# A change to a kernel

A Trainium2 kernel in Tile. Each change is traced through the code before it is run; then its result is given, and at the end why.

## The inputs

The reference program's inputs, by name, type and shape:

~~~text
x: float32 [4, 512, 288]
cond_1152: float32 [4, 288]
L0_cond_P: float32 [288, 64]
L0_cond_W: float32 [2016, 288]
L0_cond_b: float32 [2016]
L1_cond_W_qkv: float32 [288, 864]
L1_cond_b_qkv: float32 [864]
L1_cond_W_proj: float32 [288, 288]
L1_cond_b_proj: float32 [288]
L1_cond_W_fc1: float32 [288, 1152]
L1_cond_b_fc1: float32 [1152]
L1_cond_W_fc2: float32 [1152, 288]
L1_cond_b_fc2: float32 [288]
L1_cond_W_ada: float32 [288, 1728]
L1_cond_b_ada: float32 [1728]
L2_cond_w_qkv: float32 [288, 864]
L2_cond_b_qkv: float32 [864]
L2_cond_w_proj: float32 [288, 288]
L2_cond_b_proj: float32 [288]
L2_cond_qn_g: float32 [18]
L2_cond_qn_b: float32 [18]
L2_cond_kn_g: float32 [18]
L2_cond_kn_b: float32 [18]
L2_cond_w1: float32 [288, 1152]
L2_cond_b1: float32 [1152]
L2_cond_w2: float32 [1152, 288]
L2_cond_b2: float32 [288]
L2_cond_w_ada: float32 [288, 1728]
L2_cond_b_ada: float32 [1728]
L3_cond_w_adaln: float32 [288, 1728]
L3_cond_b_adaln: float32 [1728]
L3_cond_w_qkv: float32 [288, 864]
L3_cond_b_qkv: float32 [864]
L3_cond_w_proj: float32 [288, 288]
L3_cond_b_proj: float32 [288]
L3_cond_w_gate: float32 [288, 4]
L3_cond_w1: float32 [4, 288, 1152]
L3_cond_b1: float32 [4, 1152]
L3_cond_w2: float32 [4, 1152, 288]
L3_cond_b2: float32 [4, 288]
~~~

## The kernel

This version passes the check below. Parts that the changes do not touch are left out, as marked.

~~~python
import itertools
from contextlib import ExitStack
import concourse.bass as bass
import concourse.tile as tile
from concourse import mybir
from concourse._compat import with_exitstack
from concourse.masks import make_identity
F32 = mybir.dt.float32
AF = mybir.ActivationFunctionType
ALU = mybir.AluOpType
AX = mybir.AxisListType
PSUM = bass.MemoryType.PSUM
# ... lines 13 to 20 stand in the diff
D = 64
NSK = D * (D - 1) // 2
SQUARINGS = 16
ORDER = 10
SCALE = HD ** -0.5
DIAG = 1e-30
@with_exitstack
def cond_seq_kernel(ctx: ExitStack, tc: tile.TileContext, a: dict, out: bass.AP):
# ... lines 29 to 40 left out
    matmul, transpose = InOrder(nc.tensor).matmul, InOrder(nc.tensor).transpose
    dma = nc.sync.dma_start
    ctx.enter_context(nc.allow_non_contiguous_dma(reason="small vectors and padded heads"))
    const = ctx.enter_context(tc.tile_pool(name="const", bufs=1))
    wattn = ctx.enter_context(tc.tile_pool(name="wattn", bufs=2))
# ... lines 46 to 56 stand in the diff
    dma(P_in, a["L0_cond_P"].rearrange("(k p) d -> p k d", p=KP))
    cond = const.tile([B, C], F32, name="cond")
    nc.scalar.dma_start(cond, a["cond_1152"])
    x = []
    for b in range(B):
        xb = const.tile([128, NT, C], F32, name=f"x{b}")
        nc.scalar.dma_start(xb, a["x"][b].rearrange("(p j) c -> p j c", j=NT))
        x.append(xb)
    ident = const.tile([128, 128], F32, name="ident")
    make_identity(nc, ident)
    ones = const.tile([1, 128], F32, name="ones")
    nc.gpsimd.memset(ones, 1.0)
    eps6 = const.tile([128, 1], F32, name="eps6")
# ... lines 70 to 83 stand in the diff
        nc.gpsimd.affine_select(
            out=sumsel[:, g, 4 * g:4 * g + 4], in_=sumsel[:, g, 4 * g:4 * g + 4],
            compare_op=ALU.not_equal, fill=1.0, base=-HD,
            pattern=[[-HS, 4]], channel_multiplier=1,
# ... lines 88 to 149 stand in the diff
    nc.gpsimd.memset(scT[KP:KP + 1, KC - 1, :], 1.0)
    pt = pmm("p_sc")
    for k in range(KC):
        transpose(pt[:KP, k * B:(k + 1) * B], sc[:, k * KP:(k + 1) * KP], ident[:B, :B])
# ... lines 154 to 169 stand in the diff
        X = l0.tile([D, 2 * D], F32, name="X")
        At = l0.tile([D, C], F32, name="At")
        Wt = l0.tile([D, D], F32, name="Wt")
        pt = pmm("p_G")
        for k in range(KC):
            matmul(pt[:D, :D], P_in[:, k, :], P_in[:, k, :], start=(k == 0), stop=(k == KC - 1))
        nc.vector.scalar_tensor_tensor(X[:, :D], ident[:D, :D], DIAG, pt[:D, :D], ALU.mult, ALU.add)
        nc.vector.tensor_copy(X[:, D:], ident[:D, :D])
        pt = pmm("p_At")
        for k in range(KC):
            transpose(pt[:D, k * KP:(k + 1) * KP], P_in[:, k, :], ident[:KP, :KP])
        nc.vector.tensor_copy(Wt, pt[:D, :D])
        nc.scalar.copy(At, pt[:D, :C])
        minus = l0.tile([D, D], F32, name="minus")
        nc.gpsimd.memset(minus, -1.0)
        nc.gpsimd.affine_select(out=minus, in_=minus, compare_op=ALU.is_gt, fill=0.0, base=0,
                                pattern=[[-1, D]], channel_multiplier=1)
# ... lines 187 to 220 left out
        def skew_and_exp():
# ... lines 222 to 237 left out
            pv = pmm("p_v")
# ... lines 239 to 257 left out
            for h in range(2):
                r = slice(h * D, (h + 1) * D)
                nc.gpsimd.affine_select(out=up[r], in_=up[r], compare_op=ALU.is_gt, fill=0.0, base=0,
                                        pattern=[[0, 2], [1, D]], channel_multiplier=-1)
            for _ in range(2 * 20 - 1):
                yield
            pt = pmm("p_up")
# ... lines 265 to 269 left out
            S = l0.tile([128, 4, D], F32, name="S")
# ... lines 271 to 283 left out
            E = S
            for n in range(ORDER, 1, -1):
                p = products(f"p_ser{n}", S, E)
                yield
                E = l0w.tile([128, 4, D], F32, tag="E", name=f"ser{n}")
# ... lines 289 to 291 left out
            for n in range(SQUARINGS):
                p = products(f"p_sq{n}", E, E)
                yield
                E2 = l0w.tile([128, 4, D], F32, tag="E", name=f"sq{n}")
                dve(nc.vector.scalar_tensor_tensor(E2.rearrange("i m j -> i (m j)"), E.rearrange("i m j -> i (m j)"),
                                                   2.0, p, ALU.mult, ALU.add))
                E = E2
                yield
            Eb = l0.tile([D, B, D], F32, name="Eb")
            for b in range(B):
                nc.scalar.copy(Eb[:, b, :], E[(b % 2) * D:(b % 2 + 1) * D, 2 + b // 2, :])
            Rm.append(Eb)
        def modulations():
            md = l0.tile([128, C], F32, name="md")
            nc.gpsimd.memset(md, 0.0)
            was = {}
            def load(n):
                w, bias = (("L1_cond_W_ada", "L1_cond_b_ada"), ("L2_cond_w_ada", "L2_cond_b_ada"),
                           ("L3_cond_w_adaln", "L3_cond_b_adaln"))[n // 2]
                wa = was[n] = l0w.tile([KP + 1, KC, 3 * C], F32, tag="wa", name=f"wa{n}", bufs=2)
                cols = slice(n % 2 * 3 * C, (n % 2 + 1) * 3 * C)
                nc.scalar.dma_start(wa[0:KP], a[w][:, cols].rearrange("(k p) n -> p k n", p=KP))
                nc.scalar.dma_start(wa[KP:KP + 1, KC - 1, :], row(a[bias][cols]))
            for n in range(2):
                load(n)
            yield
# ... lines 318 to 324 stand in the diff
                    for s in range(3):
                        matmul(p[s * 32:s * 32 + B, :C], scT[0:kk(k), k, :],
                                         was[n][0:kk(k), k, s * C:(s + 1) * C], start=(k == 0), stop=(k == KC - 1))
                for s in range(2):
                    q = (2 * half + s) * 32
                    nc.scalar.copy(md[q:q + B], p[s * 32:s * 32 + B, :C])
                nc.scalar.copy(gr[:, half, :], p[64:64 + B, :C])
                dma(grow[(n * B):(n + 1) * B, :], gr[:, half, :])
                yield
                if n + 2 < 6:
                    load(n + 2)
# ... lines 336 to 344 stand in the diff
                yield
        def featT():
# ... lines 347 to 353 stand in the diff
        gram_step(0)
        for i in range(D):
            if i + 1 < D:
                gram_step(i + 1)
            next(main, None)
            sign_step(i)
            next(main, None)
            next(side, None)
            if i == 40:
                WA.append(load_attn(0, "L1_cond_W_qkv", "L1_cond_b_qkv", "L1_cond_W_proj", "L1_cond_b_proj"))
                WM.append(load_mlp(0, "L1_cond_W_fc1", "L1_cond_b_fc1", "L1_cond_W_fc2", "L1_cond_b_fc2"))
        for _ in main:
            pass
        for _ in side:
            pass
        E = Rm[0]
        dg = l0.tile([D, 4], F32, name="dg")
        norm, rnorm, sign4 = (dg[:, n:n + 1] for n in range(3))
        junk = l0.tile([D, D], F32, name="junk")
        nc.vector.scalar_tensor_tensor(junk, Nm, 2.0, ident[:D, :D], ALU.mult, ALU.mult, accum_out=norm)
        nc.vector.reciprocal(rnorm, norm)
        pt = pmm("p_E")
        transpose(pt[:D, :D], X[:, D:], ident[:D, :D])
        Em = l0.tile([D, D], F32, name="Em")
        nc.scalar.copy(Em, pt[:D, :D])
        pt = pmm("p_Q")
        matmul(pt[:D, :C], Em, At, start=True, stop=True)
        nc.vector.tensor_scalar_mul(QT, pt[:D, :C], rnorm)
        pt = pmm("p_U")
# ... lines 383 to 407 left out
    NB, LOOK = 3 * B, 10
    work = ctx.enter_context(tc.tile_pool(name="work", bufs=2))
    def normalize(l, part, b, after=None):
        while after is not None and after not in done:
            yield
        xn = []
        mv = work.tile([128, NT, 2], F32, tag="mv", name=f"mv{l}_{part}_{b}")
        for j in range(NT):
            s6 = work.tile([128, 6], F32, tag="s6", name=f"s6_{l}_{part}_{b}_{j}", bufs=4)
            vector.bn_stats(s6, x[b][:, j, :])
            vector.bn_aggr(mv[:, j, :], s6)
            yield
        r = work.tile([128, 2, NT], F32, tag="rstd", name=f"rstd{l}_{part}_{b}")
        y, t, var = r[:, 0, :], r[:, 1, :], mv[:, :, 1]
        scalar.activation(y, var, AF.Ln, bias=eps6)
        scalar.activation(y, y, AF.Exp, scale=-0.5)
        yield
        vector.scalar_tensor_tensor(t, var, 1e-6, y, ALU.add, ALU.mult)
        vector.tensor_mul(t, t, y)
        vector.tensor_scalar(t, t, -0.5, 1.5, ALU.mult, ALU.add)
# ... lines 428 to 434 stand in the diff
        XN[l, part, b] = xn
    XN, done = {}, set()
# ... lines 437 to 443 stand in the diff
        r = (2 * l + part) * B + b
        matmul(p[:, :C], ident[:6 * B, r:r + 1].to_broadcast([6 * B, 128]), grow, start=True, stop=True)
        t = work.tile([128, C], F32, tag="gate", name=f"gate{l}_{part}_{b}")
        scalar.copy(t, p[:, :C])
        return t
    def add_gated(l, part, b, j, src, g):
# ... lines 450 to 465 stand in the diff
    def mlp_out(l, b, j, gs, w2, b2):
        p = pmm(f"p_y{l}_{b}_{j}")
        for f in range(NF):
            matmul(p[:, :C], gs[f][:, j * 128:(j + 1) * 128], w2[:, f, :], start=(f == 0),
                             stop=(b2 is None and f == NF - 1))
        if b2 is not None:
            matmul(p[:, :C], ones, b2, start=False, stop=True)
        return p[:, :C]
    def preload():
        tc.keep_in_program_order(nc.scalar.preload_act_table_set("natural_log_exp_and_others"))
    def expert(e, pool=None):
# ... lines 477 to 588 stand in the diff
            dma(r, R.pop(n).rearrange("h (q c) -> (h q) c", c=64))
            yield
# ... lines 591 to 604 stand in the diff
            for _ in inverse:
                pass
            gt = gate(l, 0, b)
            yield 0.5
            for j in range(NT):
                p = pmm(f"p_o{n}_{j}")
                for g in range(NG):
                    matmul(p[:, :C], o[g][:, j * 128:(j + 1) * 128], WA[l][2][:, g, :],
                                     start=(g == 0), stop=(g == NG - 1))
                    if g == 1:
                        yield 0.98
                add_gated(l, 0, b, j, p[:, :C], gt)
                if j == NT - 1:
                    done.add(n)
# ... lines 619 to 627 stand in the diff
        def attend(n, fill, total, norms):
            left = 0.0
            for step in range(8 * NG):
                g, s = divmod(step, 8)
# ... lines 632 to 638 stand in the diff
                if s == 8 - 2 and G + 1 < NG * NB:
                    take_maxima(G + 1)
                if s % 2 == 0:
                    give_values()
# ... lines 643 to 652 stand in the diff
                pass
            for _ in norms:
                pass
        def give_values():
            if not ready:
                return
            G, c = ready.pop()
            if c == 0:
                PO[0] = pacc(f"p_av{G}")
            sum_values(G, PO[0], c, E[:2])
            del E[:2]
            if c == NT - 1:
                t = at.tile([128, T], F32, tag="o", name=f"o{G}", bufs=7)
                scalar.copy(t, PO[0])
                n, g = divmod(G, NG)
                O[n].append(t)
                if g == 0:
                    R[n] = scratch.tile([H, T], F32, tag="sd", name=f"sd{n}")
                dma(R[n][4 * g:4 * g + 4, :], t.rearrange("(h r) c -> h r c", r=HS)[:, HD])
        def weave(gens, order):
            for c in order:
                if c != ".":
                    next(gens["LI".index(c) if len(gens) > 1 else 0], None)
                yield
        def until_none(gen):
            for cost in gen:
# ... lines 679 to 723 stand in the diff
                WM.append(load_mlp(1, "L2_cond_w1", "L2_cond_b1", "L2_cond_w2", "L2_cond_b2"))
            if n == 2 * B:
                WM.append(expert(0))
        give_values()
        for _ in finish(NB - 1, invert(NB - 1)):
            pass
# ... lines 730 to 740 stand in the diff
        p = pacc("p_logit")
# ... lines 742 to 750 stand in the diff
        nc.vector.tensor_reduce(mx, lg, AX.X, ALU.max)
        ex = pool.tile([128, n16, NE], F32, name="ex")
        nc.vector.tensor_sub(ex, lg, mx.to_broadcast([128, n16, NE]))
        nc.scalar.activation(ex, ex, AF.Exp)
        rank = pool.tile([128, n16, NE], F32, name="rank")
        for e in range(NE):
            nc.gpsimd.memset(rank[:, :, e:e + 1], float(NE - 1 - e))
        cmp = pool.tile([128, n16, 1], F32, name="cmp")
        for i in range(NE):
            for e in range(i + 1, NE):
                nc.vector.tensor_tensor(cmp, lg[:, :, i:i + 1], lg[:, :, e:e + 1], ALU.is_ge)
                nc.vector.tensor_sub(rank[:, :, i:i + 1], rank[:, :, i:i + 1], cmp)
                nc.vector.tensor_add(rank[:, :, e:e + 1], rank[:, :, e:e + 1], cmp)
        cw = pool.tile([128, n16, NE], F32, name="cw")
        nc.vector.scalar_tensor_tensor(cw.rearrange("p n e -> p (n e)"), rank.rearrange("p n e -> p (n e)"),
                                       1.5, ex.rearrange("p n e -> p (n e)"), ALU.is_lt, ALU.mult)
        tot = pool.tile([128, n16, 1], F32, name="tot")
        nc.vector.tensor_reduce(tot, cw, AX.X, ALU.add)
        nc.vector.reciprocal(tot, tot)
        nc.vector.tensor_mul(cw, cw, tot.to_broadcast([128, n16, NE]))
        acc = []
        for b in range(B):
            p = pmm(f"p_cw{b}")
            for j in range(NT):
                transpose(p[:NE, j * 128:(j + 1) * 128], cw[:, b * NT + j, :], ident)
            cwT = pool2.tile([NE, T], F32, tag="cwT", name=f"cwT{b}")
            nc.scalar.copy(cwT, p[:NE, :])
            t = pool.tile([128, NT, C], F32, name=f"acc{b}")
            for j in range(NT):
                p = pmm(f"p_b2{b}_{j}")
                matmul(p[:, :C], cwT[:, j * 128:(j + 1) * 128], b2e, start=True, stop=True)
                nc.scalar.copy(t[:, j, :], p[:, :C])
# ... lines 783 to 794 stand in the diff
                                                   cw[:, n, e:e + 1], acc[b][:, j, :], ALU.mult, ALU.add)
                    if gt is not None:
                        add_gated(l, 1, b, j, acc[b][:, j, :], gt)
                if gt is not None:
                    dma(out[b].rearrange("(p j) c -> p j c", j=NT), x[b])
_INS = ['x', 'cond_1152', 'L0_cond_P', 'L0_cond_W', 'L0_cond_b',
        'L1_cond_W_qkv', 'L1_cond_b_qkv', 'L1_cond_W_proj', 'L1_cond_b_proj', 'L1_cond_W_fc1', 'L1_cond_b_fc1',
        'L1_cond_W_fc2', 'L1_cond_b_fc2', 'L1_cond_W_ada', 'L1_cond_b_ada',
        'L2_cond_w_qkv', 'L2_cond_b_qkv', 'L2_cond_w_proj', 'L2_cond_b_proj', 'L2_cond_qn_g', 'L2_cond_qn_b',
        'L2_cond_kn_g', 'L2_cond_kn_b', 'L2_cond_w1', 'L2_cond_b1', 'L2_cond_w2', 'L2_cond_b2', 'L2_cond_w_ada',
        'L2_cond_b_ada',
        'L3_cond_w_adaln', 'L3_cond_b_adaln', 'L3_cond_w_qkv', 'L3_cond_b_qkv', 'L3_cond_w_proj',
        'L3_cond_b_proj', 'L3_cond_w_gate', 'L3_cond_w1', 'L3_cond_b1', 'L3_cond_w2', 'L3_cond_b2']
_OUTS = [((4, 512, 288), 'float32')]
def kernel(**inputs):
# ... lines 810 to 812 left out
    from concourse import mybir as _mybir
    from concourse.bass_utils import run_bass_kernel_spmd as _run
# ... lines 815 to 821 left out
    for i, (shape, dtype) in enumerate(_OUTS):
        dt = _mybir.dt.from_np(_np.dtype(dtype))
        outs.append(nc.dram_tensor(f"out_{i}_dram", shape, dt, kind="ExternalOutput").ap())
# ... lines 825 to 828 left out
~~~

## The check

Each version is built for the chip and then run in the instruction-level simulator with its race detector on. The run must end, and the outputs must be finite and agree with the reference within bounds. A version can fail by a data race, a semaphore race, a deadlock, NaN or inf, wrong values, a read of memory that it has not written, or a refusal by the build. The simulator fills memory that was never written with NaN and refuses most reads of bytes that still belong to an earlier tile. Tile gives a tile its slot at its first write; tiles of one tag take their slots in the order in which the code first writes them, while other ready work may be reordered; a deadlock over slots is found when the kernel is built.

## Change 1, to the kernel above

~~~diff
--- before.py
+++ after.py
@@ -13,8 +13,14 @@
 B, T, C = 4, 512, 288
 NT = 4
 KC, KP = 3, 96
+KW, TAIL, STRIPS = 2, 32, 3
 H, HD, HS = 16, 18, 32
+VS = HD + 1
 NG = 4
+HP = 7
+QP = HP * HD
+QK = 2 * C
+NQ = -(-QK // QP)
 FF = 1152
 NF = FF // 128
 NE = 4
@@ -46,11 +52,11 @@
     wmlp = ctx.enter_context(tc.tile_pool(name="wmlp", bufs=1))
     ps = ctx.enter_context(tc.tile_pool(name="ps", bufs=2, space=PSUM))
     def pmm(name):
-        return ps.tile([128, 512], F32, tag="mm", name=name)
+        return ps.tile([128, 512], F32, tag="mm", name=name, bufs=3)
     def pbig(name):
         return ps.tile([128, 2, 512], F32, tag="big", name=name)
     def pacc(name):
-        return ps.tile([128, 512], F32, tag="acc", name=name)
+        return ps.tile([128, 512], F32, tag="acc", name=name, bufs=1)
     def row(v):
         return v.rearrange("(o n) -> o n", o=1)
     P_in = const.tile([KP, KC, D], F32, name="P_in")
@@ -70,14 +76,6 @@
     nc.gpsimd.memset(eps6, 1e-6)
     eps5 = const.tile([128, 1], F32, name="eps5")
     nc.gpsimd.memset(eps5, 1e-5)
-    bcast = const.tile([H, NG, 128], F32, name="bcast")
-    nc.gpsimd.memset(bcast, 0.0)
-    nc.gpsimd.affine_select(
-        out=bcast.rearrange("m g (h r) -> m g h r", r=HS),
-        in_=bcast.rearrange("m g (h r) -> m g h r", r=HS),
-        compare_op=ALU.not_equal, fill=1.0, base=0,
-        pattern=[[-4, NG], [-1, 4], [0, HS]], channel_multiplier=1,
-    )
     sumsel = const.tile([128, NG, H], F32, name="sumsel")
     nc.gpsimd.memset(sumsel, 0.0)
     for g in range(NG):
@@ -88,62 +86,88 @@
         )
     ones18 = const.tile([128, 1], F32, name="ones18")
     nc.vector.tensor_reduce(ones18, sumsel[:, 0, 0:4], AX.X, ALU.add)
-    def head_mask(t, width, val):
-        nc.gpsimd.memset(t, val)
-        for base, mult in ((0, 1), (HD - 1, -1)):
-            nc.gpsimd.affine_select(
-                out=t, in_=t, compare_op=ALU.is_ge, fill=0.0, base=base,
-                pattern=[[-mult * HS, 4], [0, width]], channel_multiplier=mult,
-            )
-    varsel = const.tile([128, 4, HS], F32, name="varsel")
-    head_mask(varsel, HS, 1.0 / HD)
-    def feat_tile(pool, name):
-        t = pool.tile([KP + 1, KC, T], F32, name=name)
-        nc.gpsimd.memset(t[KP:KP + 1, KC - 1, :], 1.0)
-        return t
-    hT = [feat_tile(const, f"hT{i}") for i in range(2)]
+    varsel = const.tile([QP, HP, HD], F32, name="varsel")
+    nc.gpsimd.memset(varsel, 1.0 / HD)
+    for base, mult in ((0, 1), (HD - 1, -1)):
+        nc.gpsimd.affine_select(
+            out=varsel, in_=varsel, compare_op=ALU.is_ge, fill=0.0, base=base,
+            pattern=[[-mult * HD, HP], [0, HD]], channel_multiplier=mult,
+        )
+    hT = [const.tile([128, KW + 1, T], F32, name=f"hT{i}") for i in range(2)]
     def kk(k):
         return KP + 1 if k == KC - 1 else KP
-    def mm_c(o, lhs, rhs):
-        for k in range(KC):
-            matmul(o, lhs(k, kk(k)), rhs(k, kk(k)), start=(k == 0), stop=(k == KC - 1))
+    def strip(i):
+        return slice(i * TAIL, (i + 1) * TAIL)
     WA, WM = [], []
     def load(t, src):
         tc.keep_in_program_order(dma(t, src))
+    def load_features(t, src):
+        load(t[:, 0:KW, :], src[0:KW * 128].rearrange("(k p) n -> p k n", p=128))
+        for i in range(STRIPS):
+            load(t[strip(i), KW, :], src[KW * 128:])
     def load_attn(l, w_qkv, b_qkv, w_proj, b_proj):
         w_qkv, b_qkv, w_proj, b_proj = a[w_qkv], a[b_qkv], a[w_proj], a[b_proj]
-        wqk = wattn.tile([KP + 1, KC, 2, H, HS], F32, tag="wqk", name=f"wqk{l}")
-        nc.gpsimd.memset(wqk.rearrange("p k s h r -> p (k s h r)"), 0.0)
-        nc.gpsimd.memset(wqk[KP:KP + 1, KC - 1, 1, :, HD:HD + 1], 1.0)
-        wv = wattn.tile([KP + 1, KC, C], F32, tag="wv", name=f"wv{l}")
+        wqk = wattn.tile([128, KW + 1, QK], F32, tag="wqk", name=f"wqk{l}")
+        load_features(wqk, w_qkv[:, 0:QK])
+        wv = wattn.tile([128, KW + 1, C], F32, tag="wv", name=f"wv{l}")
+        load_features(wv, w_qkv[:, QK:])
+        brow = wattn.tile([1, QK], F32, tag="brow", name=f"brow{l}", bufs=1)
+        load(brow, row(b_qkv[0:QK]))
+        bv = wattn.tile([128, NG, HS], F32, tag="bv", name=f"bv{l}", bufs=1)
+        nc.gpsimd.memset(bv, 0.0)
         wp = wattn.tile([128, NG, C], F32, tag="wp", name=f"wp{l}")
         nc.gpsimd.memset(wp, 0.0)
-        for s in range(2):
-            cols = slice(s * C, (s + 1) * C)
-            for k in range(KC):
-                load(wqk[0:KP, k, s, :, 0:HD],
-                     w_qkv[k * KP:(k + 1) * KP, cols].rearrange("p (h d) -> p h d", d=HD))
-            load(wqk[KP:KP + 1, KC - 1, s, :, 0:HD], row(b_qkv[cols]).rearrange("o (h d) -> o h d", d=HD))
-        load(wv[0:KP], w_qkv[:, 2 * C:3 * C].rearrange("(k p) n -> p k n", p=KP))
-        load(wv[KP:KP + 1, KC - 1, :], row(b_qkv[2 * C:3 * C]))
         w4 = w_proj.rearrange("(g h d) n -> h d g n", g=NG, d=HD)
+        b4 = b_qkv[QK:].rearrange("(g h d o) -> h d g o", g=NG, d=HD, o=1)
         for h in range(4):
             load(wp[h * HS:h * HS + HD], w4[h])
+            load(bv[h * HS:h * HS + HD, :, HD:HD + 1], b4[h])
         load(wp[HD:HD + 1, 0, :], row(b_proj))
-        return wqk, wv, wp
+        return wqk, wv, wp, brow, bv
+    def to_columns(name, r):
+        p = pmm(f"p_{name}")
+        for m in range(NQ):
+            w = min(QP, QK - m * QP)
+            matmul(p[0:w, m:m + 1], r[:, m * QP:m * QP + w], ones[:, 0:1], start=True, stop=True)
+        t = const.tile([QP, NQ], F32, name=name)
+        scalar.copy(t[:, 0:NQ - 1], p[0:QP, 0:NQ - 1])
+        scalar.copy(t[0:w, NQ - 1:NQ], p[0:w, NQ - 1:NQ])
+        return t
+    def prepare_attn(l):
+        wqk, wv, wp, brow, bv = WA[l]
+        parts = wqk[:, 0:KW, :], wqk[0:STRIPS * TAIL, KW:, :]
+        if l == 1:
+            for i, t in enumerate([w.rearrange("p k (h d) -> p (k h) d", d=HD) for w in parts]
+                                  + [brow.rearrange("p (h d) -> p h d", d=HD)]):
+                m = wattn.tile([t.shape[0], t.shape[1], 1], F32, tag=f"wmean{i}", name=f"wmean{i}", bufs=1)
+                nc.vector.tensor_reduce(m, t, AX.X, ALU.add)
+                nc.gpsimd.tensor_scalar_mul(m, m, -1.0 / HD)
+                nc.gpsimd.tensor_add(t, t, m.to_broadcast(list(t.shape)))
+        else:
+            for t in (*(w[:, :, 0:C] for w in parts), brow[:, 0:C]):
+                nc.gpsimd.tensor_scalar_mul(t, t, SCALE)
+    def prepare_attn2(l):
+        wqk, wv, wp, brow, bv = WA[l]
+        p = pmm(f"p_bv{l}")
+        for g in range(NG):
+            matmul(p[0:HS, :C], bv[:, g, :], wp[:, g, :], start=(g == 0), stop=(g == NG - 1))
+        vector.tensor_add(wp[0:HS, 0, :], wp[0:HS, 0, :], p[0:HS, :C])
+        QB[l] = to_columns(f"qkb{l}", brow)
+    QB = {}
     def load_mlp(l, w1, b1, w2, b2=None, pool=None):
         w1, b1, w2 = (a[v] if isinstance(v, str) else v for v in (w1, b1, w2))
         pool = pool or wmlp
-        t1 = pool.tile([KP + 1, KC, FF], F32, tag="w1", name=f"w1_{l}")
-        load(t1[0:KP], w1.rearrange("(k p) n -> p k n", p=KP))
-        load(t1[KP:KP + 1, KC - 1, :], row(b1))
+        t1 = pool.tile([128, KW + 1, FF], F32, tag="w1", name=f"w1_{l}")
+        load_features(t1, w1)
+        t4 = pool.tile([128, NF], F32, tag="b1", name=f"b1_{l}")
+        load(t4, b1.rearrange("(f p) -> p f", p=128))
         t2 = pool.tile([128, NF, C], F32, tag="w2", name=f"w2_{l}")
         load(t2, w2.rearrange("(f p) n -> p f n", p=128))
         if b2 is None:
-            return t1, t2, None
+            return t1, t2, None, t4
         t3 = pool.tile([1, C], F32, tag="b2", name=f"b2_{l}")
         load(t3, row(a[b2]))
-        return t1, t2, t3
+        return t1, t2, t3, t4
     sc = const.tile([B, C], F32, name="sc")
     nc.scalar.activation(sc, cond, AF.Silu)
     scT = const.tile([KP + 1, KC, B], F32, name="scT")
@@ -154,16 +178,15 @@
     nc.vector.tensor_copy(scT[0:KP].rearrange("p k b -> p (k b)"), pt[:KP, :KC * B])
     modT = []
     grow = const.tile([6 * B, C], F32, name="grow")
-    def to_featT(dst, b, src, scale=None, bias=None):
-        for k in range(KC):
+    def to_featT(dst, b, src, scale, bias, strips):
+        for k in range(KW + 1):
             p = pmm(f"p_t{b}_{k}")
+            w = 128 if k < KW else TAIL
             for j in range(NT):
-                transpose(p[:KP, j * 128:(j + 1) * 128], src[j][:, k * KP:(k + 1) * KP], ident)
-            if scale is None:
-                scalar.copy(dst[0:KP, k, :], p[:KP, :])
-            else:
-                scalar.activation(dst[0:KP, k, :], p[:KP, :], AF.Identity,
-                                     bias=bias[:, k, b:b + 1], scale=scale[:, k, b:b + 1])
+                transpose(p[:w, j * 128:(j + 1) * 128], src[j][:, k * 128:k * 128 + w], ident)
+            for i in range(1 if k < KW else strips):
+                r = slice(i * TAIL, i * TAIL + w)
+                scalar.activation(dst[r, k, :], p[:w, :], AF.Identity, bias=bias[r, k, b:b + 1], scale=scale[r, k, b:b + 1])
             yield
     with tc.tile_pool(name="l0", bufs=1) as l0, tc.tile_pool(name="l0w", bufs=2) as l0w, \
             tc.tile_pool(name="scratch", bufs=1, space=bass.MemoryType.DRAM) as scratch:
@@ -318,7 +341,8 @@
             for n in range(6):
                 l, half = divmod(n, 2)
                 if half == 0:
-                    mt = const.tile([KP, 4, KC, B], F32, name=f"modT{l}")
+                    mt = const.tile([128, 4, KW + 1, B], F32, name=f"modT{l}")
+                    nc.gpsimd.memset(mt, 0.0)
                     gr = l0w.tile([B, 2, C], F32, tag="gr", name=f"gr{l}", bufs=1)
                 p = pmm(f"p_mod{n}")
                 for k in range(KC):
@@ -336,9 +360,12 @@
                 yield
                 if half:
                     pt = pmm(f"p_modT{l}")
-                    for k in range(KC):
-                        transpose(pt[:KP, k * 128:(k + 1) * 128], md[:, k * KP:(k + 1) * KP], ident)
-                    nc.scalar.copy(mt, pt[:KP, :KC * 128].rearrange("p (k s r) -> p s k r", k=KC, r=32)[:, :, :, :B])
+                    for k in range(KW + 1):
+                        w = 128 if k < KW else TAIL
+                        transpose(pt[:w, k * 128:(k + 1) * 128], md[:, k * 128:k * 128 + w], ident)
+                        for i in range(1 if k < KW else STRIPS):
+                            nc.scalar.copy(mt[i * TAIL:i * TAIL + w, :, k, :],
+                                           pt[:w, k * 128:(k + 1) * 128].rearrange("p (s r) -> p s r", r=32)[:, :, :B])
                     for s in (1, 3):
                         nc.gpsimd.tensor_scalar_add(mt[:, s], mt[:, s], 1.0)
                     modT.append(mt)
@@ -347,7 +374,11 @@
             for b in range(B):
                 t = l0.tile([KP, KC, T], F32, name=f"xT{b}")
                 xT.append(t)
-                for _ in to_featT(t, b, [x[b][:, j, :] for j in range(NT)]):
+                for k in range(KC):
+                    p = pmm(f"p_t{b}_{k}")
+                    for j in range(NT):
+                        transpose(p[:KP, j * 128:(j + 1) * 128], x[b][:, j, k * KP:(k + 1) * KP], ident)
+                    scalar.copy(t[:, k, :], p[:KP, :])
                     yield
         Rm, xT = [], []
         main, side = skew_and_exp(), itertools.chain(featT(), modulations())
@@ -428,7 +459,7 @@
         vector.tensor_mul(y, y, t)
         yield
         for j in range(NT):
-            t = work.tile([128, C], F32, tag="xn", name=f"xn{l}_{part}_{b}_{j}", bufs=6)
+            t = work.tile([128, C], F32, tag="xn", name=f"xn{l}_{part}_{b}_{j}", bufs=8)
             vector.tensor_scalar(t, x[b][:, j, :], mv[:, j, 0:1], y[:, j:j + 1], ALU.subtract, ALU.mult)
             xn.append(t)
             yield
@@ -437,7 +468,7 @@
     def layernorm(l, part, b, dst, norm):
         for _ in norm:
             pass
-        for _ in to_featT(dst, b, XN.pop((l, part, b)), modT[l][:, 2 * part + 1], modT[l][:, 2 * part]):
+        for _ in to_featT(dst, b, XN.pop((l, part, b)), modT[l][:, 2 * part + 1], modT[l][:, 2 * part], 2 + part):
             yield 0.6
     def gate(l, part, b):
         p = pmm(f"p_gate{l}_{part}_{b}")
@@ -450,16 +481,23 @@
         t = work.tile([128, C], F32, tag="gated", name=f"gated{l}_{part}_{b}_{j}", bufs=3)
         vector.tensor_mul(t, src, g)
         nc.gpsimd.tensor_add(x[b][:, j, :], x[b][:, j, :], t)
-    def hidden(pool, tag, bufs, l, b, h, w1, func, between=lambda: None):
+    def hidden(pool, tag, bufs, l, b, h, w1, b1, func, between=lambda: None):
         gs = []
-        for f0 in range(0, NF, 2):
-            fs = range(f0, min(f0 + 2, NF))
+        for f0 in range(0, NF, 3):
             p = pbig(f"p_h{l}_{b}_{f0}")
-            for n, f in enumerate(fs):
-                mm_c(p[:, n, :], lambda k, m: w1[0:m, k, f * 128:(f + 1) * 128], lambda k, m: h[0:m, k, :])
-            t = pool.tile([128, 2, T], F32, tag=tag, name=f"hid{l}_{b}_{f0}", bufs=bufs)
-            scalar.activation(t[:, :len(fs), :], p[:, :len(fs), :], func)
-            gs += [t[:, n, :] for n in range(len(fs))]
+            p = [p[:, 0, :], p[:, 1, :], pmm(f"p_h{l}_{b}_{f0 + 2}")]
+            cols = [slice((f0 + i) * 128, (f0 + i + 1) * 128) for i in range(3)]
+            for i in range(3):
+                for k in range(KW):
+                    matmul(p[i], w1[:, k, cols[i]], h[:, k, :], start=(k == 0), stop=False)
+            for i in range(3):
+                matmul(p[i], w1[strip(i), KW, cols[i]], h[strip(i), KW, :], start=False, stop=True)
+            for i in range(3):
+                f = f0 + i
+                if f % 2 == 0:
+                    t = pool.tile([128, 2, T], F32, tag=tag, name=f"hid{l}_{b}_{f}", bufs=bufs)
+                scalar.activation(t[:, f % 2, :], p[i], func, bias=b1[:, f:f + 1])
+                gs.append(t[:, f % 2, :])
             if f0 == 0:
                 between()
         return gs
@@ -477,112 +515,130 @@
         return load_mlp(f"e{e}", a["L3_cond_w1"][e], a["L3_cond_b1"][e], a["L3_cond_w2"][e], pool=pool)
     with tc.tile_pool(name="attn", bufs=2) as at, \
             tc.tile_pool(name="sums", bufs=2, space=bass.MemoryType.DRAM) as scratch:
-        p4 = at.tile([128, 4], F32, name="p4", bufs=1)
-        nc.gpsimd.memset(p4, 0.0)
-        for n, name in enumerate(("L2_cond_qn_g", "L2_cond_qn_b", "L2_cond_kn_g", "L2_cond_kn_b")):
-            for h in range(4):
-                load(p4[h * HS:h * HS + HD, n:n + 1], a[name].rearrange("(d o) -> d o", o=1))
-        nc.gpsimd.tensor_scalar_mul(p4[:, 0:2], p4[:, 0:2], SCALE)
-        nc.gpsimd.tensor_add(p4[:, 3:4], p4[:, 3:4], ones18)
-        V, M = [], []
+        gains = []
+        for n, name in enumerate(("n_g", "n_b")):
+            r = at.tile([1, 2, HD], F32, tag="r18", name=f"r{name}")
+            for s, w in enumerate(("L2_cond_q", "L2_cond_k")):
+                load(r[:, s, :], row(a[w + name]))
+            nc.gpsimd.tensor_scalar_mul(r[:, 0, :], r[:, 0, :], SCALE)
+            t = at.tile([128, 2, T], F32, tag="e", name=f"rr{name}", bufs=6)[0:1].rearrange("p s n -> p (s n)")[:, 0:QK]
+            for s in range(2):
+                nc.gpsimd.tensor_copy(t[:, s * C:(s + 1) * C].rearrange("p (h d) -> p h d", d=HD),
+                                      r[:, s:s + 1, :].to_broadcast([1, H, HD]))
+            gains.append(to_columns(f"q{name}", t))
+        Q, K = [], []
         for i in range(2):
-            t = at.tile([128, NT, H, HS], F32, name=f"V{i}", tag=f"V{i}", bufs=1)
-            nc.gpsimd.memset(t.rearrange("p j h r -> p (j h r)"), 0.0)
-            nc.gpsimd.memset(t[:, :, :, HD:HD + 1], 1.0)
-            V.append(t)
+            t = at.tile([128, NG, T], F32, name=f"Q{i}", tag=f"Q{i}", bufs=1)
+            nc.gpsimd.memset(t, 0.0)
+            Q.append(t)
+            t = at.tile([128, NG, T], F32, name=f"K{i}", tag=f"K{i}", bufs=1)
+            nc.gpsimd.memset(t, 0.0)
+            nc.gpsimd.tensor_scalar_add(t, t, ones18)
+            K.append(t)
+        zero = scratch.tile([4, NG * T], F32, name="zero", tag="zero", bufs=1)
+        dma(zero, Q[0][0:4].rearrange("p g t -> p (g t)"))
+        V, VW, M = [], [], []
+        for i in range(2):
+            t = at.tile([128, NT, VS * H + HS - VS], F32, name=f"V{i}", tag=f"V{i}", bufs=1)
+            nc.gpsimd.memset(t.rearrange("p j n -> p (j n)"), 0.0)
+            v = t[:, :, 0:VS * H].rearrange("p j (h r) -> p j h r", r=VS)
+            for j in range(NT):
+                nc.gpsimd.memset(v[:, j, :, HD:VS], 1.0)
+            V.append(v)
+            VW.append(t)
             t = at.tile([128, NT, 4, HS], F32, name=f"M{i}", tag=f"M{i}", bufs=1)
             nc.gpsimd.memset(t, 0.0)
             M.append(t)
-        Q = [[None] * NG for _ in range(NB)]
-        K = [[None] * NG for _ in range(NB)]
         O = [[] for _ in range(NB)]
-        H2 = {}
-        def center_heads(wqk):
-            w = wqk.rearrange("p k s h r -> p (k s h) r")[:, :, 0:HD]
-            m = work.tile([KP + 1, KC * 2 * H, 1], F32, tag="wmean", name="wmean", bufs=1)
-            vector.tensor_reduce(m, w, AX.X, ALU.add)
-            nc.gpsimd.tensor_scalar_mul(m, m, -1.0 / HD)
-            nc.gpsimd.tensor_add(w, w, m.to_broadcast([KP + 1, KC * 2 * H, HD]))
         def project(n, norm):
             l, b = divmod(n, B)
-            wqk, wv, _ = WA[l]
-            h = hT[n % 2]
+            wqk, wv = WA[l][:2]
+            h = hT[0]
             yield from layernorm(l, 0, b, h, norm)
-            def qk_tiles(g):
-                raw = []
-                for s in range(2):
-                    p = pmm(f"p_qk{n}_{s}_{g}")
-                    for k in range(KC):
-                        m = kk(k)
-                        matmul(p, wqk[0:m, k, s, 4 * g:4 * g + 4, :].rearrange("p h r -> p (h r)"),
-                               h[0:m, k, :], start=(k == 0), stop=(k == KC - 1))
-                        if k < KC - 1:
-                            yield 0.86
-                    t = at.tile([128, T], F32, tag=f"qk{s}", name=f"qk{n}_{s}_{g}", bufs=6)
+            qd = scratch.tile([2 * H, HD, T], F32, tag="qd", name=f"qd{n}")
+            flat = qd.rearrange("h d t -> (h d) t")
+            def qk_job(m):
+                w = min(QP, QK - m * QP)
+                cols = slice(m * QP, m * QP + w)
+                p = pmm(f"p_qk{n}_{m}")
+                def evict():
+                    bias = QB[l][0:w, m:m + 1]
+                    t = at.tile([QP, T], F32, tag="stage", name=f"stage{n}_{m}", bufs=3)[0:w]
                     if l != 1:
-                        (Q, K)[s][n][g] = t
-                        if s == 0:
-                            scalar.activation(t, p, AF.Copy, scale=SCALE)
-                        else:
-                            vector.tensor_copy(t, p)
+                        scalar.activation(t, p[0:w], AF.Identity, bias=bias)
+                    else:
+                        tmp = at.tile([128, 2, T], F32, tag="e", name=f"tmp{n}_{m}", bufs=6)
+                        sq, rs = tmp[0:w, 0, :], tmp[0:w, 1, :]
+                        scalar.activation(sq, p[0:w], AF.Square, bias=bias)
+                        vector.tensor_scalar(t, p[0:w], bias, None, ALU.add)
+                        yield 0.0
+                        pv = pmm(f"p_var{n}_{m}")
+                        matmul(pv[0:w], varsel.rearrange("p h d -> p (h d)")[0:w, 0:w], sq, start=True, stop=True)
+                        scalar.activation(rs, pv[0:w], AF.Ln, bias=eps5[0:w])
+                        scalar.activation(rs, rs, AF.Exp, scale=-0.5)
                         yield 0.86
-                        continue
-                    tmp = at.tile([128, 2, T], F32, tag="e", name=f"tmp{n}_{s}_{g}", bufs=6)
-                    raw.append((t, tmp[:, 0, :], tmp[:, 1, :]))
-                    vector.tensor_copy(t, p)
-                    scalar.activation(tmp[:, 0, :], p, AF.Square)
-                    yield 0.86
-                for s, (t, sq, rs) in enumerate(raw):
-                    p = pmm(f"p_var{n}_{s}_{g}")
-                    matmul(p, varsel.rearrange("p h r -> p (h r)"), sq, start=True, stop=True)
-                    scalar.activation(rs, p, AF.Ln, bias=eps5)
-                    scalar.activation(rs, rs, AF.Exp, scale=-0.5)
-                    yield 0.86
-                for s, (t, sq, rs) in enumerate(raw):
-                    vector.scalar_tensor_tensor(t, t, p4[:, 2 * s:2 * s + 1], rs, ALU.mult, ALU.mult)
-                    nc.gpsimd.tensor_scalar(t, t, p4[:, 2 * s + 1:2 * s + 2], None, ALU.add)
-                    (Q, K)[s][n][g] = t
-                    yield 0.1
-            def v_tile(j):
+                        vector.scalar_tensor_tensor(t, t, gains[0][0:w, m:m + 1], rs, ALU.mult, ALU.mult)
+                        nc.gpsimd.tensor_scalar(t, t, gains[1][0:w, m:m + 1], None, ALU.add)
+                    dma(flat[cols], t)
+                return p[0:w], 0.86, lambda k, r: (wqk[r, k, cols], h[r, k, :]), evict
+            def v_job(j):
                 p = pmm(f"p_v{n}_{j}")
-                mm_c(p[:, :C], lambda k, m: h[0:m, k, j * 128:(j + 1) * 128], lambda k, m: wv[0:m, k, :])
-                vector.tensor_copy(V[n % 2][:, j, :, 0:HD], p[:, :C].rearrange("p (h d) -> p h d", d=HD))
-                yield 1.47
-            for g in range(2):
-                yield from qk_tiles(g)
-            for j in range(NT):
-                yield from v_tile(j)
-            yield None
-            for g in range(2, NG):
-                yield from qk_tiles(g)
+                def evict():
+                    vector.tensor_copy(V[n % 2][:, j, :, 0:HD], p[:, :C].rearrange("p (h d) -> p h d", d=HD))
+                    yield from ()
+                return p[:, :C], 0.49, lambda k, r: (h[r, k, j * 128:(j + 1) * 128], wv[r, k, :]), evict
+            jobs = [(qk_job, m) for m in range(NQ)] + [(v_job, j) for j in range(NT)]
+            for i in range(0, len(jobs), 2):
+                pair = []
+                for job, arg in jobs[i:i + 2]:
+                    p, cost, operands, evict = job(arg)
+                    for k in range(KW):
+                        matmul(p, *operands(k, slice(0, 128)), start=(k == 0), stop=False)
+                        yield cost
+                    pair.append((p, operands, evict))
+                for q, (p, operands, evict) in enumerate(pair):
+                    matmul(p, *operands(KW, strip(q)), start=False, stop=True)
+                ev = [evict() or () for p, operands, evict in pair]
+                yield 0.95
+                for parts in itertools.zip_longest(*ev, fillvalue=0.0):
+                    yield sum(parts)
+                if i <= NQ - 1 < i + 2:
+                    src = qd.rearrange("(s g i) d t -> s i d g t", s=2, i=4)
+                    for s, t in enumerate((Q[n % 2], K[n % 2])):
+                        for q in range(4):
+                            dma(t[q * HS:q * HS + HD], src[s, q])
+                    dma(Q[n % 2].rearrange("(i r) g t -> i r (g t)", r=HS)[:, HD], zero)
+                    there.add(n)
+                    yield None
         def maxima(G, step):
             n, g = divmod(G, NG)
             j, hp = divmod(step, 2)
             p = pbig(f"p_s{G}_{step}")
             for i in range(2):
                 r = slice((2 * hp + i) * HS, (2 * hp + i + 1) * HS)
-                matmul(p[:, i, :], Q[n][g][r, j * 128:(j + 1) * 128], K[n][g][r, :], start=True, stop=True)
+                matmul(p[:, i, :], Q[n % 2][r, g, j * 128:(j + 1) * 128], K[n % 2][r, g, :], start=True, stop=True)
             vector.tensor_reduce(M[G % 2][:, j, 2 * hp:2 * hp + 2, HD:HD + 1], p, AX.X, ALU.max)
         def take_maxima(G):
             n, g = divmod(G, NG)
             p = pmm(f"p_m{G}")
             for j in range(NT):
                 transpose(p[:, j * 128:(j + 1) * 128], M[G % 2][:, j].rearrange("p h r -> p (h r)"), ident)
-            vector.tensor_sub(Q[n][g], Q[n][g], p)
+            vector.tensor_sub(Q[n % 2][:, g, :], Q[n % 2][:, g, :], p)
         def weigh(G, step):
             n, g = divmod(G, NG)
             c, hp = step // 2, 1 - step % 2
             p = pbig(f"p_st{G}_{step}")
             for i in range(2):
                 r = slice((2 * hp + i) * HS, (2 * hp + i + 1) * HS)
-                matmul(p[:, i, :], K[n][g][r, c * 128:(c + 1) * 128], Q[n][g][r, :], start=True, stop=True)
+                matmul(p[:, i, :], K[n % 2][r, g, c * 128:(c + 1) * 128], Q[n % 2][r, g, :], start=True, stop=True)
             e = at.tile([128, 2, T], F32, tag="e", name=f"e{G}_{step}", bufs=6)
             scalar.activation(e, p, AF.Exp)
             return e
         def sum_values(G, po, c, es):
             n, g = divmod(G, NG)
             for h in range(4):
-                matmul(po[h * HS:(h + 1) * HS, :], V[n % 2][:, c, 4 * g + h, :], es[1 - h // 2][:, h % 2, :],
+                v = (4 * g + h) * VS
+                matmul(po[h * HS:(h + 1) * HS, :], VW[n % 2][:, c, v:v + HS], es[1 - h // 2][:, h % 2, :],
                                  start=(c == 0), stop=(c == NT - 1))
         def invert(n):
             r = at.tile([128, 64], F32, tag="sums", name=f"sums{n}")
@@ -591,14 +647,19 @@
             vector.reciprocal(r, r)
             rd = scratch.tile([H, T], F32, tag="rd", name=f"rd{n}")
             dma(rd.rearrange("h (q c) -> (h q) c", c=64), r)
-            rb = at.tile([128, NG, T], F32, tag="rb", name=f"rb{n}", bufs=1)
+            rbs = []
             for g in range(NG):
+                rb = at.tile([128, T], F32, tag="rb", name=f"rb{n}_{g}", bufs=2)
                 for h in range(4):
-                    dma(rb[h * HS:(h + 1) * HS, g, :], rd[4 * g + h:4 * g + h + 1, :].to_broadcast([HS, T]))
-            yield
-            for g in range(NG):
-                vector.tensor_mul(O[n][g], O[n][g], rb[:, g, :])
-                yield
+                    dma(rb[h * HS:(h + 1) * HS, :], rd[4 * g + h:4 * g + h + 1, :].to_broadcast([HS, T]))
+                rbs.append(rb)
+                if g == 1:
+                    yield
+                if g >= 1:
+                    vector.tensor_mul(O[n][g - 1], O[n][g - 1], rbs[g - 1])
+                    yield
+            vector.tensor_mul(O[n][g], O[n][g], rbs[g])
+            yield
         def finish(n, inverse):
             l, b = divmod(n, B)
             o = O[n]
@@ -619,9 +680,9 @@
                 yield 0.98
         def mlp(n):
             l, b = divmod(n, B)
-            w1, w2, b2 = WM[l]
+            w1, w2, b2, b1 = WM[l]
             gt = gate(l, 1, b)
-            gs = hidden(at, "e", 6, l, b, H2.pop(n), w1, (AF.Gelu_apprx_tanh, AF.Gelu)[l], give_values)
+            gs = hidden(at, "e", 6, l, b, hT[1], w1, b1, (AF.Gelu_apprx_tanh, AF.Gelu)[l], give_values)
             preload()
             for j in range(NT):
                 add_gated(l, 1, b, j, mlp_out(l, b, j, gs, w2, b2), gt)
@@ -632,7 +693,7 @@
                 G = NG * n + g
                 ahead, mstep = divmod(8 * G + s + LOOK, 8)
                 if ahead < NG * NB:
-                    while Q[ahead // NG][ahead % NG] is None or K[ahead // NG][ahead % NG] is None:
+                    while ahead // NG not in there:
                         next(fill)
                     maxima(ahead, mstep)
                 E.append(weigh(G, s))
@@ -643,10 +704,10 @@
                 left += total / (8 * NG) + (0.5 if s % 2 else -0.5)
                 next(norms, None)
                 while left > 0:
-                    cost = next(fill, None)
-                    if cost is None:
+                    cost = next(fill, "end")
+                    if cost == "end":
                         break
-                    left -= cost
+                    left -= cost or 0.0
                 if s % 2:
                     ready.append((G, s // 2))
             for _ in fill:
@@ -679,45 +740,52 @@
                 if cost is None:
                     return
                 yield cost
-        E, ready, PO, R = [], [], [None], {}
+        E, ready, PO, R, there = [], [], [None], {}, set()
+        prepare_attn(0)
         pinned[0] = True
         preload()
-        P = [project(0, normalize(0, 0, 0))]
+        prepare_attn2(0)
+        first = project(0, normalize(0, 0, 0))
+        for _ in first:
+            pass
+        norm = normalize(0, 0, 1)
         for t in range(LOOK):
-            while Q[0][t // 8] is None or K[0][t // 8] is None:
-                next(P[0])
             maxima(*divmod(t, 8))
             if t == 8:
                 take_maxima(0)
-            next(P[0], None)
+            next(norm, None)
         for n in range(NB):
             l, b = divmod(n, B)
             last = n and divmod(n - 1, B)
-            fill, side, total = [P[n]], [], 10.3 + (3.9 if l == 1 else 0.0)
+            fill, side, total = [], [], 0.0
+            if n == 1 or n == B + 1:
+                WA.append(load_attn(l + 1, *(("L2_cond_w_qkv", "L2_cond_b_qkv", "L2_cond_w_proj", "L2_cond_b_proj"),
+                                             ("L3_cond_w_qkv", "L3_cond_b_qkv", "L3_cond_w_proj", "L3_cond_b_proj"))[l]))
+            if n == 2 or n == B + 2:
+                prepare_attn(l + 1)
             if n + 1 < NB:
-                norm = normalize((n + 1) // B, 0, (n + 1) % B)
-                side.append(norm)
+                new = project(n + 1, norm)
+                fill.append(until_none(new))
+                total += 15.3 + (4.5 if (n + 1) // B == 1 else 0.0)
             if n:
                 inverse = invert(n - 1)
-                side = [weave([norm, inverse], "ILLILLLLIIIILLL")] if n + 1 < NB else [weave([inverse], "I..I....IIII")]
+                side.append(weave([inverse], "I..I....IIII"))
                 fill.append(finish(n - 1, inverse))
                 total += 8.3
             if n + 1 < NB:
-                P.append(project(n + 1, norm))
-                fill.append(until_none(P[n + 1]))
-                total += 18.0 + (3.9 if (n + 1) // B == 1 else 0.0)
+                fill.append(new)
+                total += 5.7
             if n and last[0] < 2:
-                norm = normalize(last[0], 1, last[1], n - 1)
+                norm2 = normalize(last[0], 1, last[1], n - 1)
+                side.append(norm2)
+                fill.append(layernorm(last[0], 1, last[1], hT[1], norm2))
+                total += 1.8
+            if n + 2 < NB:
+                norm = normalize((n + 2) // B, 0, (n + 2) % B)
                 side.append(norm)
-                H2[n - 1] = hT[n % 2]
-                fill.append(layernorm(last[0], 1, last[1], H2[n - 1], norm))
-                total += 1.8
-            if n == 1 or n == B + 1:
-                WA.append(load_attn(l + 1, *(("L2_cond_w_qkv", "L2_cond_b_qkv", "L2_cond_w_proj", "L2_cond_b_proj"),
-                                             ("L3_cond_w_qkv", "L3_cond_b_qkv", "L3_cond_w_proj", "L3_cond_b_proj"))[l]))
-                if l == 0:
-                    center_heads(WA[1][0])
             attend(n, itertools.chain(*fill), total, itertools.chain(*side))
+            if n == 2 or n == B + 2:
+                prepare_attn2(l + 1)
             if 1 <= n <= 2 * B:
                 mlp(n - 1)
             if n == B:
@@ -730,11 +798,11 @@
         pinned[0] = False
     l, n16 = 2, B * NT
     with tc.tile_pool(name="moe", bufs=1) as pool, tc.tile_pool(name="moe2", bufs=2) as pool2:
-        wg = pool.tile([KP, KC, NE], F32, name="wg")
-        load(wg, a["L3_cond_w_gate"].rearrange("(k p) e -> p k e", p=KP))
+        wg = pool.tile([128, KW + 1, NE], F32, name="wg")
+        load_features(wg, a["L3_cond_w_gate"])
         b2e = pool.tile([NE, C], F32, name="b2e")
         load(b2e, a["L3_cond_b2"])
-        hT += [feat_tile(pool, f"hT{i}") for i in range(2, B)]
+        hT += [pool.tile([128, KW + 1, T], F32, name=f"hT{i}") for i in range(2, B)]
         for b in range(B):
             for _ in layernorm(l, 1, b, hT[b], normalize(l, 1, b)):
                 pass
@@ -742,9 +810,10 @@
         for b in range(B):
             for j in range(NT):
                 n = b * NT + j
-                for k in range(KC):
-                    matmul(p[:, n * NE:(n + 1) * NE], hT[b][0:KP, k, j * 128:(j + 1) * 128],
-                                     wg[:, k, :], start=(k == 0), stop=(k == KC - 1))
+                for k in range(KW + 1):
+                    r = slice(0, 128 if k < KW else TAIL)
+                    matmul(p[:, n * NE:(n + 1) * NE], hT[b][r, k, j * 128:(j + 1) * 128],
+                                     wg[r, k, :], start=(k == 0), stop=(k == KW))
         lg = pool.tile([128, n16, NE], F32, name="lg")
         nc.vector.tensor_copy(lg.rearrange("p n e -> p (n e)"), p[:, :n16 * NE])
         mx = pool.tile([128, n16, 1], F32, name="mx")
@@ -783,12 +852,12 @@
             acc.append(t)
         weights = WM[-1]
         for e in range(NE):
-            t1, t2, _ = weights
+            t1, t2, _, t4 = weights
             if e + 1 < NE:
                 weights = expert(e + 1, wmlp if e % 2 else pool)
             for b in range(B):
                 gt = gate(l, 1, b) if e == NE - 1 else None
-                gs = hidden(pool, "hid", 7, f"e{e}", b, hT[b], t1, AF.Gelu_apprx_tanh)
+                gs = hidden(pool, "hid", 7, f"e{e}", b, hT[b], t1, t4, AF.Gelu_apprx_tanh)
                 for j in range(NT):
                     n = b * NT + j
                     nc.vector.scalar_tensor_tensor(acc[b][:, j, :], mlp_out(f"e{e}", b, j, gs, t2, None),
~~~

### Trace

1. Hunks in order, alterations only.
 - Constants: KW=2, TAIL=32, STRIPS=3, VS=19, HP=7, QP=126, QK=576, NQ=5.
 - PSUM: tag "mm" 2→3 bufs, "acc" 2→1.
 - `bcast` removed; `varsel` becomes [126,7,18]; `hT` becomes [128,3,T], without a ones row.
 - Weights: 128-row chunks plus a 32-row tail in three strips; new `brow`, `bv`, `b1`, `to_columns`, `prepare_attn`, `prepare_attn2`.
 - `to_featT` writes tail strips with affine operands; `mt` becomes [128,4,3,B]; `featT` is inlined; xn bufs 6→8.
 - `hidden` takes three banks per trip.
 - Attention: permanent Q, K, V, a DRAM bounce `qd`, DRAM `zero`, "stage", "rb" bufs 2; `project` is made of paired jobs.
 - Main loop is rescheduled. The MoE uses the strips and `t4`.

2. PSUM space: mm 3 + big 2·2 + acc 1 = 8 banks. That is exactly the eight 2 KiB banks of the Trainium skill's PSUM page. In printed code "acc" holds one `PO[0]` at a time (c=0..3, then `scalar.copy(t, PO[0])`), and later `p_logit`. The layer-0 bodies at 187–220 and 239–291 are left out; whether they keep two "acc" tiles alive cannot be read.

3. SBUF during attention, in bytes per partition.
 - const: about 37632.
 - wattn: 2·(6912+3456+4608)+2304+512+512 = 33280.
 - wmlp: 13824+10368+1152+64 = 25408.
 - work: 64+128+64+9216+2304+3456 = 15232.
 - attn: e 24576, o 14336, Q and K 32768, stage 6144, rb 4096, V 10176, M 4096, sums 512, r18 320 = 97024.
 - Total 208576 against about 212,800.
 The old version, by the same count, has 211616 (padded `wqk` at 24576, rb 8192, V 16384, qk 24576, bcast 2048). The new one is about 3 KB smaller, so unseen constants that fitted before still fit.

4. Are tail rows written before they are read? `load(t[strip(i), KW, :], src[KW * 128:])` fills rows 0–95 of slot 2. `prepare_attn` touches `wqk[0:STRIPS * TAIL, KW:, :]`, which leaves rows 96–127 out. `hT[0]` in `project` gets strips 0 and 1 (part 0 gives 2), and pairs use `strip(q)`, q in 0,1. `hidden` uses strips 0–2 of part 1, which gives 3. The MoE gate reads rows 0–31. `mt` is zeroed first, and strips 0–2 are copied from `pt[:w]`, so `bias[r, k, b:b+1]` is written in each strip. No unwritten row is read.

5. Row tiles: `matmul(p[i], w1[strip(i), KW, ...])` sends row groups 0, 32 and 64 to three different banks. The PSUM page forbids simultaneous writes from different row tiles to one bank. Each bank sees full-height matmuls and then one strip; a full-height one occupies every row group, so a strip cannot run beside it. `project` pairs likewise use two banks. Accumulation: k=0 starts, the strip stops, and nothing else enters that bank meanwhile.

6. `to_columns`: m=0..3 have w=126, m=4 has w=72. `r[:, m*QP:m*QP+w]` is [1,w] and `ones[:, 0:1]` is [1,1], so the output is [w,1]. Each `start=True` clears bits in the bank, not data, so earlier columns survive. The copies cover 126 rows of 4 columns and 72 rows of the last. Readers use `[0:w, m:m+1]`, so the unwritten corner stays unread.

7. Job generators, nine jobs: (q0,q1),(q2,q3),(q4,v0),(v1,v2),(v3). Do closures bind late? `p`, `w`, `cols` and `m` are locals of each `qk_job` call, so no. `zip_longest` advances both evictions even when neither yields. At i=4 the test `i <= NQ - 1 < i + 2` is 4<=4<6, after `dma(flat[cols], t)` of m=4. `qd` rows are (s,g,i,d); `src[s, q]` is [18,4,512], matching `t[q * HS:q * HS + HD]`.

8. Row 18 of Q and K: K gets zeros plus `ones18`, which is 1 at partitions 18, 50, 82, 114. Q row 18 is reset from `zero` each time, then `take_maxima` makes it −max. `Q[n % 2]` is rewritten in attend(n−1), after all `weigh` of n−2. For n=0, `first` is exhausted before `maxima`. `while ahead // NG not in there` first asks for n+1 at step 22, and `until_none(new)` leads `fill`, so it cannot run dry.

9. V stride 19 with 32 columns read: the last head starts at 285 and ends at 317, the tile width. Output rows 19–31 hold the next head's finite sums; `wp` is zero there. `row` HD still holds the sum of weights. Is the value bias kept? `bv` is nonzero only in column 18, so only row 18 of `wp[0:HS, 0, :]` gains Σ b_v·W, where normalised O is 1. This equals the old bias.

10. Scaling: layers 0 and 2 scale both Q columns and `brow` by SCALE before `to_columns`. Layer 1 centres weights and bias (576 = 32·18, so (k h) merges), squares p+bias, averages with a block-diagonal `varsel` (72 is 4 whole heads), then applies gains with the query half scaled. Preparation of layer 1 happens around n=2, and its first projection is at n=3. Layer 2 likewise at n=6 and n=7.

11. Slots. "mm": an open pair holds two; one `take_maxima` can fall between its four yields and takes the third, then drains. `pv` comes after p was read twice. "e": E holds at most 3, plus two `tmp` = 5 of 6. In `hidden` five tiles are made (f=0,2,4,6,8); with two pending E, f=0 and 2 make four before `between()` frees them. "xn": norm(n+1) is transposed at the head of `fill`, then norm2 (4) and norm(n+2) (4) make 8. "rb": rb2 is written after the multiply by rb0. "brow"/"bv", one buffer each, are read in `prepare_attn2` before the next `load_attn`, at n=1 and n=5. `wattn` slot 0 is free at n=5, since finish(3) ran at n=4.

12. Order of x: norm(n+2) reads x after mlp(n−2), which ran at the end of attend(n−1). norm2 waits for `done`. `invert(n-1)` starts through `norms`, after `give_values()` of step 0 or of `hidden`, so `R` exists. hT[1] is read in `mlp` after `fill` is drained.

13. Legality: ScalarE copies from partitions 0–31 to starts 32 and 64 stay on quadrant starts. GpSimd touches SBUF only. VectorE adds have one PSUM input. The `b1` load has non-contiguous DMA allowed.

14. No followed suspicion ended in a fault. The riskiest new access is the strip read `h[strip(i), KW, :]` at i=2, closed by `2 + part` in `layernorm`. What remains is the single "acc" buffer in left-out layer-0 code, where a deadlock would be the form of failure. The forecast is a pass.

Verdict before the run: it passes the check (chance of passing: 77 in 100).

### Result

The version passed the check. It also gave the right result on a Trainium2 chip.

## Why change 1 passed

A near version read memory that it had not written, or went out of bounds:

~~~text
RuntimeError: Attempt to read data for sbuf tensor wqk0_1349 (id: 149) accessed memory that's partially uninitialized
~~~

From that version to this one:

~~~diff
--- before.py
+++ after.py
@@ -136,14 +136,15 @@
     def prepare_attn(l):
         wqk, wv, wp, brow, bv = WA[l]
+        parts = wqk[:, 0:KW, :], wqk[0:STRIPS * TAIL, KW:, :]
         if l == 1:
-            for t, n in ((wqk.rearrange("p k (h d) -> p (k h) d", d=HD), 128),
-                         (brow.rearrange("p (h d) -> p h d", d=HD), 1)):
-                m = wattn.tile([n, t.shape[1], 1], F32, tag=f"wmean{n}", name=f"wmean{n}", bufs=1)
+            for i, t in enumerate([w.rearrange("p k (h d) -> p (k h) d", d=HD) for w in parts]
+                                  + [brow.rearrange("p (h d) -> p h d", d=HD)]):
+                m = wattn.tile([t.shape[0], t.shape[1], 1], F32, tag=f"wmean{i}", name=f"wmean{i}", bufs=1)
                 nc.vector.tensor_reduce(m, t, AX.X, ALU.add)
                 nc.gpsimd.tensor_scalar_mul(m, m, -1.0 / HD)
                 nc.gpsimd.tensor_add(t, t, m.to_broadcast(list(t.shape)))
         else:
-            nc.gpsimd.tensor_scalar_mul(wqk[:, :, 0:C], wqk[:, :, 0:C], SCALE)
-            nc.gpsimd.tensor_scalar_mul(brow[:, 0:C], brow[:, 0:C], SCALE)
+            for t in (*(w[:, :, 0:C] for w in parts), brow[:, 0:C]):
+                nc.gpsimd.tensor_scalar_mul(t, t, SCALE)
     def prepare_attn2(l):
         wqk, wv, wp, brow, bv = WA[l]
~~~

The easiest place to break was the scaling and centring of `wqk` in place. `load_features` writes all 128 rows of slots 0 and 1. Of slot 2 it writes only `t[strip(i), KW, :]` for three strips of 32 rows, so rows 96 to 127 of that slot are never written.

The near version ran `nc.gpsimd.tensor_scalar_mul(wqk[:, :, 0:C], wqk[:, :, 0:C], SCALE)` over all 128 rows of all three slots. Its message names `wqk0`, the layer 0 tile, which goes through that `else` branch. The message does not print the instruction, but the two versions differ only in `prepare_attn`, and of the changed lines only that one touches `wqk0`. The near version's layer 1 branch reduced the same 128 rows, but its fault is not run.

The passing version splits the tile with `parts = wqk[:, 0:KW, :], wqk[0:STRIPS * TAIL, KW:, :]`. Slot 2 is then touched on rows 0 to 95 only, and the matmuls read only `strip(q)`, rows 0 to 63. The deciding rule is the checker's refusal of unwritten reads, from the stated check and the message. In the near code no matmul shown reads those rows, so harm on a chip is doubtful, and that version has no chip run shown.

The trace in hindsight. The forecast was right. Step 4 decided it: it named the unwritten rows 96–127 and the slice in `prepare_attn` that leaves them out, which is exactly the near version's fault. One figure in step 3 is off: by its own method the old version's printed tiles sum to 211584 bytes, not 211616, which leaves the saving at about 3 KB. Recounted: 8 PSUM banks, 576 = 32·18, the last head at 285 to 317, step 22, and the 208576-byte total from its listed parts. Step 2 left open whether left-out layer 0 code holds two "acc" tiles; the pass settles that no slot deadlock arises. Step 3's const figure of 37632 is the sum of the printed const tiles alone, so tiles in left-out lines are not in it; the build settles that everything fits. Step 14 ranked the strip read in `hidden` riskiest, while the near failure lay in `prepare_attn`, which step 4 had closed.

To carry over. When a weight tile is repacked so that its last chunk fills only some partitions, check every whole-tile in-place operation on it, such as scaling or centring, as well as the matmul operands, against the rows the loads write.
